# A change to a kernel

A Trainium2 kernel in raw Bass. Each change is traced through the code before it is run; then its result is given, and at the end why.

## The inputs

From the reference program:

~~~python
kernel_name = 'mk_macaron_d2_jaxref_r8_8a33c1'
~~~

The reference program's inputs, by name, type and shape:

~~~text
L0_attn_x: float32 [4, 512, 128]
L0_attn_in_proj_w: float32 [512, 128]
L0_attn_conv_w: float32 [256, 1, 4]
L0_attn_conv_b: float32 [256]
L0_attn_x_proj_w: float32 [33, 256]
L0_attn_dt_proj_w: float32 [256, 1]
L0_attn_dt_proj_b: float32 [256]
L0_attn_A_log: float32 [256, 16]
L0_attn_D: float32 [256]
L0_attn_out_proj_w: float32 [128, 256]
L0_ffn_w1_w: float32 [512, 128]
L0_ffn_w1_s: float32 [512]
L0_ffn_w2_w: float32 [512, 128]
L0_ffn_w2_s: float32 [512]
L0_ffn_h1_w: float32 [512, 512]
L0_ffn_h1_s: float32 [512]
L0_ffn_h2_w: float32 [512, 512]
L0_ffn_h2_s: float32 [512]
L0_ffn_w3_w: float32 [128, 512]
L0_ffn_w3_s: float32 [128]
L1_attn_Wq: float32 [128, 1024]
L1_attn_bq: float32 [1024]
L1_attn_Wkv: float32 [128, 256]
L1_attn_bkv: float32 [256]
L1_attn_Wo: float32 [1024, 128]
L1_ffn_gate_w: float32 [64, 128]
L1_ffn_gate_bias: float32 [64]
L1_ffn_Wg: float32 [64, 88, 128]
L1_ffn_Wu: float32 [64, 88, 128]
L1_ffn_Wd: float32 [64, 128, 88]
L1_ffn_Sg: float32 [176, 128]
L1_ffn_Su: float32 [176, 128]
L1_ffn_Sd: float32 [128, 176]
~~~

## The kernel

This version passes the check below. Parts that the changes do not touch are left out, as marked.

~~~python
from contextlib import ExitStack
import numpy as np
import concourse.bass as bass
from concourse import mybir
P = 128
T = 512
NB = 4
NT = T * NB
HID = 512
HC = HID // P
DS = 16
MC = 2
HEADS = 8
E, I = 64, 88
NG = 8
CH = E * I // P
PAIRS = CH // 2
NTT = NT // P
EPS = 1e-5
MASKED = 1e30
GONE = -3e38
F32 = mybir.dt.float32
F32R = mybir.dt.float32r
# ... lines 24 to 29 stand in the diff
NCOL = 75
R_GB, R_BV, NROW = 0, 64, 192
K_ID, K_MASK, K_PE, K_TIE, K_ID64, K_ID32, NCONST = 0, 128, 256, 768, 832, 896, 928
W_G, W_U, W_H1, W_H2, W_3, NW = 0, 512, 1024, 3072, 5120, 5632
M_IN, M_X, M_OUT, NM = 0, 512, 578, 834
A_Q, A_K, A_V, A_O, NA = 0, 1024, 1152, 1280, 2304
S_R, S_G, S_U, NS = 0, 64, 240, 416
def program(nc, d):
    ctx = ExitStack()
    with ctx:
        def keeper(stack):
            return lambda name, shape, dt=F32: stack.enter_context(nc.sbuf_tensor(name, shape, dt))
        def sem(name):
            return ctx.enter_context(nc.semaphore(name))
        sb = keeper(ctx)
        x = sb("x", [P, NT])
        with ExitStack() as s:
            m_h = keeper(s)("m_h", [P, 4, T])
            m_hc = keeper(s)("m_hc", [P, 4, T])
        xn_hi = sb("xn_hi", [P, NT], F32R)
        xn_lo = sb("xn_lo", [P, NT], F32R)
        ln_c = sb("ln_c", [P, NT])
        ln_t = sb("ln_t", [P, NT])
        cols = sb("cols", [P, NCOL])
        rows = sb("rows", [P, NROW])
        const = sb("const", [P, NCONST])
        mean_w = sb("mean_w", [P, P])
        rstd = sb("rstd", [P, NTT])
        unused = sb("unused", [P, 24])
        w3_half = sb("w3_half", [P, 1])
        neg_a = sb("neg_a", [P, MC * DS])
        with ExitStack() as layer:
            lb = keeper(layer)
            wh, wl = lb("wh", [P, NW], F32R), lb("wl", [P, NW], F32R)
            with ExitStack() as s:
                fb = keeper(s)
                w_raw = fb("w_raw", [P, NW])
                f_s = fb("f_s", [P, HC, T])
                f_h = fb("f_h", [P, HC, T])
                hid_hi = fb("hid_hi", [P, 3, HC, T], F32R)
                hid_lo = fb("hid_lo", [P, 3, HC, T], F32R)
            with ExitStack() as s:
                fb = keeper(s)
                m_raw = fb("m_raw", [P, 2 * T])
                dt_b = m_raw[:, :].rearrange("p (m t) -> p m t", m=MC)
# ... lines 75 to 82 stand in the diff
                du = fb("du", [P, MC, NT])
# ... lines 84 to 90 stand in the diff
            ah, al = lb("ah", [P, NA], F32R), lb("al", [P, NA], F32R)
            sh, sl = lb("sh", [P, NS], F32R), lb("sl", [P, NS], F32R)
            sd_h, sd_l = lb("sd_h", [I, 2, P], F32R), lb("sd_l", [I, 2, P], F32R)
            with ExitStack() as s:
                fb = keeper(s)
                a_raw = fb("a_raw", [P, NA])
                e_raw = fb("e_raw", [P, 2, 4, P])
                eh, el = fb("eh", [P, 2, 4, P], F32R), fb("el", [P, 2, 3, P], F32R)
                rwt = fb("rwt", [P, NT], F32R)
                s_raw = fb("s_raw", [P, NS])
                sd_raw = fb("sd_raw", [I, 2, P])
                r_s = fb("r_s", [P, NTT, E])
                r_c = fb("r_c", [P, NTT, E])
                r_t = fb("r_t", [P, NTT * E])
                r_u = fb("r_u", [P, NTT * E])
                r_small = fb("r_small", [P, 4, NTT * NG])
                rw_cat = fb("rw_cat", [P, NTT, 2, E])
                e_s = fb("e_s", [P, 4, T])
                e_p = fb("e_p", [P, 2, T])
                e_h = fb("e_h", [P, 4, T])
                e_hi = fb("e_hi", [P, 4, T], F32R)
                e_lo = fb("e_lo", [P, 4, T], F32R)
# ... lines 113 to 127 left out
        ps = ctx.enter_context(nc.psum_tensor("ps", [P, 8, T], F32))
        ident = const[:, K_ID:K_ID + P]
# ... lines 130 to 138 left out
        a_in, a_hi, a_lo = sem("a_in"), sem("a_hi"), sem("a_lo")
        class Signals:
            def __init__(self, sems, base):
                self.sems, self.base = sems, base
            def __getitem__(self, name):
                return self.sems[name]
            def __call__(self, name, n):
                return self.sems[name], self.base[name] + n
        def group(tag, counts, runs):
            sems = {n: sem(f"{tag}_{n}") for n in counts}
            primed.extend(sems.values())
            return [Signals(sems, {n: 1 + k * c for n, c in counts.items()}) for k in range(runs)]
        primed, primed_all = [], sem("primed_all")
        TILES = 2 * NB + CH * NB
        ROUTE_STEPS = 25
        LN = group("ln", dict.fromkeys("mean centred squared var dev inv diag spread normed xn_hi xn_lo".split(), NB), 6)
        F1, F2 = group("ffn", {"gate": 4 * NB, "up": 4 * NB, "silu": 4 * NB, "hidden": 4 * NB, "mid": 8 * NB, "gelu": 8 * NB,
                               "hid_hi": 12 * NB, "hid_lo": 12 * NB, "out": NB, "x_new": NB}, 2)
        E1, E2 = group("moe", {"raw_in0": 32 * PAIRS, "raw_in1": 32 * PAIRS, "small_in": 32, "small_hi": 2, "small_lo": 2,
                               "logits": 2, "scores": 2, "route": ROUTE_STEPS, "routed": 2, "rw_t": 4, "rwt": 4,
                               "spread": CH * NB, "w_hi": 2 * CH, "w_lo": 2 * CH, "x_new": NB}
# ... lines 160 to 167 stand in the diff
        block = ctx.enter_context(nc.Block())
        def end_phase(eng):
            eng.drain().then_inc(phase_end, 1)
        def start_phase(eng, k):
            eng.wait_ge(phase_end, 4 * k)
        def cut(b):
            return slice(b * T, (b + 1) * T)
        def mm3(pe, out, w_hi, w_lo, x_hi, x_lo, start, stop):
            pe.matmul(out, w_hi, x_hi, start=start, stop=False, skip_group_check=True)
            pe.matmul(out, w_hi, x_lo, start=False, stop=False, skip_group_check=True)
            return pe.matmul(out, w_lo, x_hi, start=False, stop=stop, skip_group_check=True)
        def split_hi(act, hi, full):
            return act.activation(hi, full, ACT.Identity)
        def split_lo(eng, lo, full, hi):
            return eng.tensor_tensor(lo, full, hi.bitcast(F32), ALU.subtract)
        loads = []
        def load_table(act, function):
            act.activation(unused[:, len(loads):len(loads) + 1], cols[:, C_EPS:C_EPS + 1], function)
            loads.append(function)
        def ln_pe(pe, L, between=lambda b: None):
            def mean(b):
# ... lines 189 to 215 left out
        def ln_dve(dve, L, between=lambda step: None):
# ... lines 217 to 219 left out
            def diagonal(b):
# ... lines 221 to 224 left out
                dve.scalar_tensor_tensor(ln_t[:, cut(b)].rearrange("p (t n) -> p t n", t=4), ident.unsqueeze(1).broadcast_to([P, 4, P]),
                                         float(P), r.unsqueeze(2).broadcast_to([P, 4, P]), ALU.mult, ALU.mult).then_inc(L["diag"], 1)
            def normalise(b):
                dve.wait_ge(*L("spread", b + 1))
                dve.tensor_tensor(ln_c[:, cut(b)], ln_c[:, cut(b)], ps[:, 4 + b, :], ALU.mult).then_inc(L["normed"], 1)
# ... lines 230 to 275 left out
        def one_mean(pe, L, blk, bank=MEAN_BANK):
            pe.matmul(ps[:, bank, :], mean_w[:, :], x[:, blk], start=True, stop=True).then_inc(L["mean"], 1)
        def one_var(pe, L, b, bank=VAR_BANK):
# ... lines 279 to 282 left out
        def one_spread(pe, L, b, bank=SPREAD_BANK):
            pe.wait_ge(*L("diag", b + 1))
            pe.matmul(ps[:, bank, :], mean_w[:, :], one_t, start=True, stop=True).then_inc(L["spread"], 1)
        def one_centre(dve, L, b, blk, bank=MEAN_BANK):
# ... lines 287 to 289 left out
        def one_diagonal(dve, L, b):
# ... lines 291 to 293 left out
            dve.scalar_tensor_tensor(one_t.rearrange("p (t n) -> p t n", t=4), ident.unsqueeze(1).broadcast_to([P, 4, P]),
                                     float(P), one_r.unsqueeze(2).broadcast_to([P, 4, P]), ALU.mult, ALU.mult).then_inc(L["diag"], 1)
        def one_normalise(dve, L, b, bank=SPREAD_BANK):
            dve.wait_ge(*L("spread", b + 1))
            dve.tensor_tensor(one_c, one_c, ps[:, bank, :], ALU.mult).then_inc(L["normed"], 1)
# ... lines 299 to 301 left out
        def one_deviation(act, L, b, bank=VAR_BANK):
# ... lines 303 to 320 left out
        def ffn_blocks(eng, block_):
            block_(0, cut(0), None, cut(1))
            with eng.Fori(1, NB - 1) as i:
                block_(i, bass.ds(i * T, T), bass.ds((i - 1) * T, T), bass.ds((i + 1) * T, T))
            block_(NB - 1, cut(NB - 1), cut(NB - 2), None)
        def ffn_pe(pe, S, L, N):
# ... lines 327 to 337 left out
            def block_(i, blk, before, following):
                for o in range(HC):
                    u = slice(W_U + o * P, W_U + (o + 1) * P)
                    if before is not None and o == 3:
                        pe.wait_ge(*S("x_new", i))
# ... lines 343 to 366 left out
                for k in range(HC):
# ... lines 368 to 370 left out
                    if following is not None and k < HC - 1:
                        if k == 0:
                            pe.wait_ge(*L("xn_lo", i + 2))
                        gate(following, k)
# ... lines 375 to 380 left out
        def ffn_act(act, S, N):
            def block_(i, blk, before, following):
# ... lines 383 to 398 left out
        def ffn_dve(dve, S, N):
            def split(i, layer_, o):
                q = 4 * layer_ + o
                dve.tensor_copy(hid_hi[:, layer_, o, :], f_h[:, o, :]).then_inc(S["hid_hi"], 1)
                dve.wait_ge(*S("hid_hi", 12 * i + q + 1))
                split_lo(dve, hid_lo[:, layer_, o, :], f_h[:, o, :], hid_hi[:, layer_, o, :]).then_inc(S["hid_lo"], 1)
            def block_(i, blk, before, following):
                for o in range(HC):
                    dve.wait_ge(*S("up", 4 * i + o + 1))
                    dve.wait_ge(*S("silu", 4 * i + o + 1))
                    dve.scalar_tensor_tensor(f_h[:, o, :], ps[:, 4 + o, :], cols[:, C_W2 + o:C_W2 + o + 1], f_s[:, o, :],
                                             ALU.mult, ALU.mult).then_inc(S["hidden"], 1)
                    dve.wait_ge(*S("hidden", 4 * i + o + 1))
                    split(i, 0, o)
                    if before is not None and o == 0:
                        one_centre(dve, N, i - 1, before)
                if before is not None:
                    one_diagonal(dve, N, i - 1)
                    one_normalise(dve, N, i - 1)
                for layer_ in (1, 2):
                    for o in range(HC):
                        dve.wait_ge(*S("gelu", 8 * i + 4 * (layer_ - 1) + o + 1))
                        split(i, layer_, o)
                dve.wait_ge(*S("out", i + 1))
                dve.scalar_tensor_tensor(x[:, blk], ps[:, 3, :], w3_half[:, :], x[:, blk], ALU.mult, ALU.add).then_inc(S["x_new"], 1)
            ffn_blocks(dve, block_)
        def ffn_pool(pool, N):
            with pool.Fori(0, NB - 1) as i:
# ... lines 427 to 433 stand in the diff
        def scan_blocks(eng, item, finish):
            for q in range(HEAD):
                item(0, cut(0), q, False)
            with eng.Fori(0, NB - 1) as i:
                blk, following = bass.ds(i * T, T), bass.ds((i + 1) * T, T)
                for q in range(HEAD, ITEMS):
                    item(i, blk, q, False)
                for q in range(HEAD):
                    item(i + 1, following, q, False)
                    finish(i, blk, q)
            for q in range(HEAD, ITEMS):
                item(NB - 1, cut(NB - 1), q, True)
            for q in range(HEAD):
                finish(NB - 1, cut(NB - 1), q)
        def mix_pe(pe, L):
            def in_proj(i, blk):
                after(pe, "conv", 6 * i)
                after(pe, "sz", 2 * i)
                for o in range(2 * MC):
                    w = slice(M_IN + o * P, M_IN + (o + 1) * P)
                    mm3(pe, ps[:, o, :], mh[:, w], ml[:, w], xn_hi[:, blk], xn_lo[:, blk], True, True)\
                        .then_inc(M["inproj"] if o < MC else M["zproj"], 1)
            def x_proj(i):
                for m in range(MC):
# ... lines 458 to 463 stand in the diff
                    last = mm3(pe, ps[:, 5, :], dtw_hi[:, m, :], dtw_lo[:, m, :], g_hi[:, m, :], g_lo[:, m, :], m == 0, m == MC - 1)
                last.then_inc(M["bcdt"], 1)
            one_mean(pe, L, cut(LAST))
            pe.wait_ge(*M("w_lo", 1))
            in_proj(0, cut(0))
            one_var(pe, L, LAST)
            one_spread(pe, L, LAST)
            pe.wait_ge(*M("dt_w", 2))
            pe.wait_ge(*L("xn_lo", NB))
            with pe.Fori(0, NB - 1) as i:
                in_proj(i + 1, bass.ds((i + 1) * T, T))
                x_proj(i)
# ... lines 476 to 485 stand in the diff
                if q + SPREAD_AHEAD < ITEMS:
# ... lines 487 to 496 stand in the diff
                pe.matmul(ps[:, 4 + m, :], ident, m_hc[:, q % DEEP, :], start=(n == 0), stop=(n == DS - 1),
                          skip_group_check=True).then_inc(M["y_sum"], 1)
            def finish(i, blk, q):
                if q == 4:
                    after(pe, "x_new", i)
                    for m in range(MC):
                        pe.wait_ge(*M("g_lo", 2 * i + m + 1))
                        w = slice(M_OUT + m * P, M_OUT + (m + 1) * P)
# ... lines 505 to 518 stand in the diff
                for m in range(MC):
                    act.wait_ge(*M("inproj", 2 * i + m + 1))
                    after(act, "xc", 2 * (i - 1) + m + 1)
                    act.activation(m_y[:, m, :], ps[:, m, :], ACT.Identity, scale=cols[:, C_CONV + 4 * m + 3:C_CONV + 4 * m + 4],
                                   bias=cols[:, C_CB + m:C_CB + m + 1]).then_inc(M["biased"], 1)
            def silus(i, blk, out, name, source, done, count):
                for m in range(MC):
# ... lines 526 to 535 stand in the diff
                                   bias=cols[:, C_DTB + m:C_DTB + m + 1]).then_inc(M["v"], 1)
            load_table(act, ACT.Silu)
# ... lines 538 to 550 stand in the diff
                act.activation(du[:, :, cut(b)], du[:, :, cut(b)], ACT.Exp).then_inc(M["e"], 1)
            for b in range(NB):
                act.wait_ge(*M("e", b + 1))
                act.activation(du[:, :, cut(b)], du[:, :, cut(b)], ACT.Ln, bias=1.0).then_inc(M["ln"], 1)
            act.wait_ge(*M("aexp", 2))
            def item(i, blk, q, last):
                n, m = q // MC, q % MC
                if q == 0:
                    act.wait_ge(*M("dt_b", i + 1))
# ... lines 560 to 569 stand in the diff
                    for m in range(MC):
                        act.wait_ge(*M("gated", 2 * i + m + 1))
                        split_hi(act, g_hi[:, m, :], m_y[:, m, :]).then_inc(M["g_hi"], 1)
            scan_blocks(act, item, finish)
        def mix_dve(dve):
            dve.wait_ge(*M("w_lo", 1))
            for half, (src, dst) in enumerate(((mh, dtw_hi), (ml, dtw_lo))):
                v = src[:, M_X:M_X + 66].rearrange("p (m c) -> p m c", m=MC)[:, :, 0:1].bitcast(F32)
                dve.tensor_copy(dst[:, :, :], v.broadcast_to([P, MC, P])).then_inc(M["dt_w"], 1)
            def conv(i):
                for m in range(MC):
                    dve.wait_ge(*M("biased", 2 * i + m + 1))
                    for s_, j in enumerate((2, 1, 0)):
                        back = 3 - j
                        after(dve, "conv", 6 * i + 3 * m + s_)
                        dve.scalar_tensor_tensor(m_y[:, m, back:T], ps[:, m, 0:T - back], cols[:, C_CONV + 4 * m + j:C_CONV + 4 * m + j + 1],
                                                 m_y[:, m, back:T], ALU.mult, ALU.add).then_inc(M["conv"], 1)
            def split(i, blk):
                for m in range(MC):
                    dve.wait_ge(*M("xc", 2 * i + m + 1))
                    after(dve, "bcdt", i)
                    dve.tensor_copy(g_hi[:, m, :], xc[:, m, blk]).then_inc(M["xc_hi"], 1)
                    dve.wait_ge(*M("xc_hi", 2 * i + m + 1))
                    split_lo(dve, g_lo[:, m, :], xc[:, m, blk], g_hi[:, m, :]).then_inc(M["xc_lo"], 1)
            def after_proj(i, blk):
                dve.wait_ge(*M("bc_hi", i + 1))
                split_lo(dve, bc[2 * DS:4 * DS, blk], ps[0:2 * DS, 4, :], bc[0:2 * DS, blk]).then_inc(M["bc_lo"], 1)
                dve.wait_ge(*M("v", 2 * i + 2))
                dve.scalar_tensor_tensor(du[:, :, blk], dt[:, :, blk], -1.0, dt[:, :, blk], ALU.mult, ALU.min).then_inc(M["nabs"], 1)
            conv(0)
            with dve.Fori(0, NB - 1) as i:
                blk = bass.ds(i * T, T)
                split(i, blk)
                conv(i + 1)
                after_proj(i, blk)
            split(NB - 1, cut(NB - 1))
            after_proj(NB - 1, cut(NB - 1))
            dve.wait_ge(*M("aexp", 1))
            dve.tensor_scalar(neg_a[:, :], neg_a[:, :], -1.0, None, ALU.mult).then_inc(M["aexp"], 1)
            def dt_copy(i, blk):
                dve.tensor_copy(dt_b, dt[:, :, blk]).then_inc(M["dt_b"], 1)
            def softplus_end(b):
                dve.wait_ge(*M("ln", b + 1))
                dve.scalar_tensor_tensor(dt[:, :, cut(b)], dt[:, :, cut(b)], 0.0, du[:, :, cut(b)], ALU.max, ALU.add).then_inc(M["dt"], 1)
            def dt_times_xc(b):
                dve.wait_ge(*M("dt", b + 1))
                dve.tensor_tensor(du[:, :, cut(b)], dt[:, :, cut(b)], xc[:, :, cut(b)], ALU.mult).then_inc(M["du"], 1)
            softplus_end(0)
            dve.wait_ge(*M("dt", 1))
            dt_copy(0, cut(0))
            dt_times_xc(0)
            def input_term(i, blk, q):
                n, m = q // MC, q % MC
                bank = ps[:, B_BANKS[q % DEEP], :]
                dve.wait_ge(*M("b_spread", 32 * i + q + 1))
                dve.tensor_tensor(bank, du[:, m, blk], bank, ALU.mult).then_inc(M["db"], 1)
            def item(i, blk, q, last):
                following = bass.ds((i + 1) * T, T)
                if q == ITEMS - 2 and not last:
                    dve.wait_ge(*M("da", 32 * i + ITEMS))
                    dt_copy(i + 1, following)
                if q + 1 < ITEMS:
                    input_term(i, blk, q + 1)
                elif not last:
                    input_term(i + 1, following, 0)
                dve.wait_ge(*M("da", 32 * i + q + 1))
                dve.wait_ge(*M("db", 32 * i + q + 1))
                after(dve, "hc", 32 * i + q + 1 - DEEP)
                dve.tensor_tensor_scan(m_h[:, q % DEEP, :], m_da[:, q % DEEP, :], ps[:, B_BANKS[q % DEEP], :], 0.0,
                                       ALU.mult, ALU.add).then_inc(M["h"], 1)
                if isinstance(i, int) and i == 0 and q < HEAD:
# ... lines 641 to 643 left out
                        dt_times_xc(q // 2 + 1)
                    if q == HEAD - 1:
                        dve.wait_ge(*M("du", NB))
            def finish(i, blk, q):
                if q == 1:
                    for m in range(MC):
                        dve.wait_ge(*M("y_sum", 32 * i + 31 + m))
                        dve.scalar_tensor_tensor(m_y[:, m, :], xc[:, m, blk], cols[:, C_D + m:C_D + m + 1], ps[:, 4 + m, :],
                                                 ALU.mult, ALU.add).then_inc(M["ylin"], 1)
                if q == 2:
                    for m in range(MC):
                        dve.wait_ge(*M("ylin", 2 * i + m + 1))
                        dve.tensor_tensor(m_y[:, m, :], m_y[:, m, :], sz[:, m, blk], ALU.mult).then_inc(M["gated"], 1)
                if q == 4:
                    for m in range(MC):
                        dve.wait_ge(*M("g_hi", 2 * i + m + 1))
                        split_lo(dve, g_lo[:, m, :], m_y[:, m, :], g_hi[:, m, :]).then_inc(M["g_lo"], 1)
                if q == 7:
                    dve.wait_ge(*M("out", i + 1))
                    dve.tensor_tensor(x[:, blk], x[:, blk], ps[:, 6, :], ALU.add).then_inc(M["x_new"], 1)
            dve.wait_ge(*M("du", 1))
# ... lines 665 to 680 stand in the diff
        def moe_pe(pe, S, L, last_block):
            def logits(b):
                if S is E1 and b == 0:
                    pe.wait_ge(*S("small_lo", 1))
                if not last_block and b == 0:
                    pe.wait_ge(*L("centred", NB))
                pe.wait_ge(*L("xn_lo", b + 1))
                for t in range(4 * b, 4 * b + 4):
                    tt = slice(t * P, (t + 1) * P)
                    r = slice(S_R, S_R + E)
                    out = ps[:, t // 8, (t % 8) * E:(t % 8 + 1) * E]
                    pe.matmul(out, xn_hi[:, tt], sh[:, r], start=True, stop=False, skip_group_check=True)
                    pe.matmul(out, xn_hi[:, tt], sl[:, r], start=False, stop=False, skip_group_check=True)
                    last = pe.matmul(out, xn_lo[:, tt], sh[:, r], start=False, stop=True, skip_group_check=True)
                if b % 2 == 1:
                    last.then_inc(S["logits"], 1)
            if last_block:
                one_mean(pe, L, cut(LAST))
                logits(0)
                one_var(pe, L, LAST)
                logits(1)
# ... lines 702 to 709 left out
            def gate_up(t, gh, gl, uh, ul, b, rows_):
                pe.wait_ge(*S("silu", t))
                mm3(pe, ps[0:rows_, 4, :], gh, gl, xn_hi[:, cut(b)], xn_lo[:, cut(b)], True, True).then_inc(S["gate"], 1)
                pe.wait_ge(*S("gated", t))
# ... lines 714 to 762 left out
            with pe.Fori(0, PAIRS - 1) as i:
# ... lines 764 to 770 left out
        def moe_act(act, S):
            act.wait_ge(*S("small_in", 32))
            act.activation(sh[:, :], s_raw[:, :], ACT.Identity).then_inc(S["small_hi"], 1)
            act.activation(sd_h[:, :, :], sd_raw[:, :, :], ACT.Identity).then_inc(S["small_hi"], 1)
        def moe_act_tiles(act, S, attention):
# ... lines 776 to 780 left out
            def gate_up_high(i, c, read):
                act.wait_ge(*S(f"raw_in{c}", 32 * i + 32))
                act.wait_ge(*S("spread", read))
                act.activation(eh[:, c, 1:4, :], e_raw[:, c, 1:4, :], ACT.Identity).then_inc(S["w_hi"], 1)
            def down_high(i, c, read):
                act.wait_ge(*S("down", read))
                act.activation(eh[:, c, 0, :], e_raw[:, c, 0, :], ACT.Identity).then_inc(S["w_hi"], 1)
            def silu(t, buf, rows_):
                act.wait_ge(*S("gate", t + 1))
                if not (isinstance(t, int) and t < 4):
                    act.wait_ge(*S("gated", t - 3))
                act.activation(e_s[0:rows_, buf, :], ps[0:rows_, 4, :], ACT.Silu).then_inc(S["silu"], 1)
            def high(t, buf, rows_):
                act.wait_ge(*S("gated" if rows_ == I else "weighted", t + 1))
# ... lines 795 to 808 left out
            for g in range(4):
                act.wait_ge(*S("rw_t", g + 1))
                act.activation(rwt[:, cut(g)], ps[:, 6 + g % 2, :], ACT.Identity).then_inc(S["rwt"], 1)
# ... lines 812 to 825 left out
            with act.Fori(0, PAIRS - 1) as i:
# ... lines 827 to 833 left out
        def moe_pool_tiles(pool, S, attention):
# ... lines 835 to 861 left out
            with pool.Fori(0, PAIRS - 1) as i:
                pair(i, False)
            pair(PAIRS - 1, True)
        def moe_dve(dve, S):
            def shared_gate(t):
# ... lines 867 to 870 left out
                dve.tensor_tensor(e_h[0:I, t % 4, :], e_s[0:I, t % 4, :], ps[0:I, 5, :], ALU.mult).then_inc(S["gated"], 1)
# ... lines 872 to 887 left out
            bias = rows[:, R_GB:R_GB + E].unsqueeze(1).broadcast_to([P, NTT, E])
# ... lines 889 to 901 left out
            one = [s_.unsqueeze(2) for s_ in small]
# ... lines 903 to 908 left out
            other = g3.unsqueeze(2).broadcast_to([P, NTT, NG, NG])
            own = g3.unsqueeze(3).broadcast_to([P, NTT, NG, NG])
            t4 = r_t[:, :].rearrange("p (t g k) -> p t g k", g=NG, k=NG)
            tie = const[:, K_TIE:K_TIE + E].unsqueeze(1).broadcast_to([P, NTT, E])
# ... lines 913 to 915 left out
            step(dve.scalar_tensor_tensor(u3, t3, 0.0, tie, ALU.is_equal, ALU.mult))
# ... lines 917 to 919 left out
            step(dve.tensor_tensor(c8, c8, small[1].unsqueeze(2).broadcast_to([P, NGT, 8]), ALU.mult))
# ... lines 921 to 928 left out
            step(dve.scalar_tensor_tensor(u3, t3, GONE, r_s[:, :, :], ALU.is_equal, ALU.mult))
# ... lines 930 to 933 left out
            step(dve.scalar_tensor_tensor(t3, u3, 2.5, total.unsqueeze(2).broadcast_to([P, NTT, E]), ALU.mult, ALU.mult))
# ... lines 935 to 938 left out
            def gate(t, buf, rows_):
# ... lines 940 to 942 left out
                dve.tensor_tensor(e_p[0:rows_, buf % 2, :], e_s[0:rows_, buf, :], ps[0:rows_, 5, :], ALU.mult).then_inc(S["gated"], 1)
                dve.wait_ge(*S("gated", t + 1))
                dve.wait_ge(*S("h_lo", t - 3))
            with dve.Fori(0, PAIRS) as i:
                for j in range(PER):
# ... lines 948 to 950 left out
                    dve.tensor_tensor(e_h[:, j % 4, :], e_p[:, j % 2, :], ps[:, 6 + j % 2, :], ALU.mult).then_inc(S["weighted"], 1)
            for b in range(NB):
                dve.wait_ge(*S("down", SHARED + PER * (PAIRS - 1) + NB + b + 1))
                dve.scalar_tensor_tensor(x[:, cut(b)], ps[:, b, :], 0.5, x[:, cut(b)], ALU.mult, ALU.add).then_inc(S["x_new"], 1)
        def moe_load_small(sp, S):
            sp.dma_start(s_raw[:, :], d["l1_small"]).then_inc(S["small_in"], 16)
            sp.dma_start(sd_raw[:, :, :], d["sd"]).then_inc(S["small_in"], 16)
        def moe_load(sp, S):
            def chunk(i, c):
                sp.dma_start(e_raw[:, c, 0:3, :], d["experts"][bass.ds(2 * i + c, 1)].rearrange("a p k n -> p (a k) n"))\
                    .then_inc(S[f"raw_in{c}"], 16)
                sp.dma_start(e_raw[:, c, 3, :], d["pick"][bass.ds(2 * i + c, 1)].rearrange("a p n -> p (a n)"))\
# ... lines 963 to 965 left out
            with sp.Fori(0, PAIRS - 1) as i:
                for c in range(2):
                    sp.wait_ge(*S("w_lo", 4 * i + 2 * c + 2))
# ... lines 969 to 985 left out
        def att_pe(pe, L):
# ... lines 987 to 1052 left out
            def out_proj(i, h):
                pe.wait_ge(*A("o_lo", 8 * i + h + 1))
                if h == 0:
                    pe.wait_ge(*A("x_new", i))
# ... lines 1057 to 1059 left out
            def heads(i, last):
                blk, following = bass.ds(i * T, T), bass.ds((i + 1) * T, T)
                for h in range(HEADS):
# ... lines 1063 to 1067 left out
                    elif h == HEADS - 2 and not last:
                        k_proj(i + 1, following)
                    elif not last:
                        q_proj(i + 1, following, 0)
# ... lines 1072 to 1078 left out
                if not last:
                    q_proj(i + 1, following, 1)
# ... lines 1081 to 1098 left out
            with pe.Fori(0, NB - 1) as i:
                heads(i, False)
            heads(NB - 1, True)
        def att_act(act):
# ... lines 1103 to 1106 left out
            def v_high(i):
                act.wait_ge(*A("v32", i + 1))
                act.wait_ge(*A("o", 8 * i))
                act.activation(v_hi[:, :, :].rearrange("p t n -> p (t n)"), kv32[:, 1, :], ACT.Identity).then_inc(A["v_hi"], 1)
# ... lines 1111 to 1123 left out
            def output(i, h):
# ... lines 1125 to 1127 left out
                act.activation(o32[:, :], ps[:, 6, :], ACT.Identity).then_inc(A["o32"], 1)
# ... lines 1129 to 1131 left out
            def heads(i, last):
                for h in range(HEADS):
# ... lines 1134 to 1136 left out
                    for unit, (_, part, n, _) in enumerate(PT_UNITS):
                        act.wait_ge(*A("pt", 3 * (8 * i + h) + unit + 1))
                        act.wait_ge(*A("o", 8 * i + h))
                        act.activation(pt_hi[:, part, 0:n], pt_psum(unit), ACT.Identity).then_inc(A["pt_hi"], 1)
                    if h < HEADS - 2:
                        q_high(i, h + 2)
                    elif h == HEADS - 1 and not last:
# ... lines 1144 to 1155 left out
            with act.Fori(0, NB - 1) as i:
                heads(i, False)
            heads(NB - 1, True)
        def att_dve(dve, L):
            dve.tensor_copy(idr[:, :], ident).then_inc(A["mask"], 1)
            dve.tensor_copy(maskr[:, :], const[:, K_MASK:K_MASK + P]).then_inc(A["mask"], 1)
            pe_t = const[:, K_PE:K_PE + T]
            dve.tensor_scalar(k_add[:, :], pe_t, cols[:, C_BK:C_BK + 1], -SCALE, ALU.add, ALU.mult).then_inc(A["k_add"], 1)
            dve.wait_ge(*A("k_add", 1))
            def k_full(i):
                dve.wait_ge(*A("kp", i + 1))
                dve.wait_ge(*A("k_lo", i))
                dve.scalar_tensor_tensor(kv32[:, 0, :], ps[:, 5, :], -SCALE, k_add[:, :], ALU.mult, ALU.add).then_inc(A["k32"], 1)
            def v_full(i):
                dve.wait_ge(*A("vp", i + 1))
                dve.wait_ge(*A("v_lo", i))
                dve.tensor_tensor(kv32[:, 1, :].rearrange("p (t n) -> p t n", t=4), ps[:, 0, :].rearrange("p (t n) -> p t n", t=4),
                                  rows[:, R_BV:R_BV + P].unsqueeze(1).broadcast_to([P, 4, P]), ALU.add).then_inc(A["v32"], 1)
# ... lines 1174 to 1184 left out
            def normalise(i, h):
                g = 8 * i + h
                for half, tiles in enumerate(((3, 2), (0, 1))):
# ... lines 1188 to 1191 left out
                    for r in tiles:
                        n = P * (r + 1)
                        dve.tensor_scalar(p32[:, r, 0:n], p32[:, r, 0:n], st[:, h % 2, 2, r:r + 1], None, ALU.mult).then_inc(A["pn"], 1)
            def heads(i, last):
                blk = bass.ds(i * T, T) if not last else cut(i)
                for h in range(HEADS):
# ... lines 1198 to 1200 left out
                    elif h == HEADS - 2 and not last:
                        k_full(i + 1)
                    elif not last:
# ... lines 1204 to 1214 left out
                dve.tensor_tensor(x[:, blk], x[:, blk], ps[:, 7, :], ALU.add).then_inc(A["x_new"], 1)
# ... lines 1216 to 1220 left out
            with dve.Fori(0, NB - 1) as i:
                heads(i, False)
            heads(NB - 1, True)
        def att_pool(pool):
# ... lines 1225 to 1237 left out
            def heads(i, last):
                for h in range(HEADS):
# ... lines 1240 to 1243 left out
                    elif h == HEADS - 1 and not last:
                        k_low(i + 1)
                        q_low(i + 1, 0)
                    if h == 1 and not last:
                        pool.wait_ge(*A("vp", i + 1))
                        pool.tensor_copy(xb_hi[:, :], xn_hi[:, bass.ds((i + 1) * T, T)].bitcast(F32)).then_inc(A["xb_hi"], 1)
                    if h == 3 and not last:
                        pool.tensor_copy(xb_lo[:, :], xn_lo[:, bass.ds((i + 1) * T, T)].bitcast(F32)).then_inc(A["xb_lo"], 1)
                o_low(i, HEADS - 1)
                if not last:
                    v_low(i + 1)
                    q_low(i + 1, 1)
            k_low(0)
            q_low(0, 0)
            v_low(0)
            q_low(0, 1)
            with pool.Fori(0, NB - 1) as i:
                heads(i, False)
            heads(NB - 1, True)
        FFN_CUTS = (W_G, W_H1, W_H2, NW)
        @block.sync
        def _(sp):
            sp.dma_start(x[:, 0:T], d["x"][:, 0:T]).then_inc(loaded, 16)
            sp.dma_start(cols[:, :], d["cols"]).then_inc(loaded, 16)
            sp.dma_start(const[:, 0:P], d["const"][:, 0:P]).then_inc(loaded, 16)
            sp.dma_start(x[:, T:NT], d["x"][:, T:NT]).then_inc(loaded, 16)
            for k in range(3):
                w = slice(FFN_CUTS[k], FFN_CUTS[k + 1])
                sp.dma_start(w_raw[:, w], d["ffn"][:, w]).then_inc(ffn_in[k], 16)
            sp.dma_start(const[:, P:NCONST], d["const"][:, P:NCONST]).then_inc(loaded_late, 16)
            sp.dma_start(rows[:, :], d["rows"]).then_inc(loaded_late, 16)
# ... lines 1275 to 1280 stand in the diff
            sp.dma_start(a_raw[:, :], d["attn"]).then_inc(a_in, 16)
            moe_load(sp, E1)
            start_phase(sp, 5)
            moe_load(sp, E2)
            for b in range(NB):
                sp.wait_ge(*E2("x_new", b + 1))
                sp.dma_start(d["out"][:, cut(b)], x[:, cut(b)]).then_inc(stored, 16)
            sp.wait_ge(stored, 16 * NB)
        @block.tensor
        def _(pe):
            pe.wait_ge(primed_all, 1)
            pe.wait_ge(ones_set, 1)
            pe.wait_ge(loaded, 64)
            ffn_pe(pe, F1, LN[0], LN[1])
            end_phase(pe)
            start_phase(pe, 1)
            mix_pe(pe, LN[1])
            end_phase(pe)
            start_phase(pe, 2)
            ffn_pe(pe, F2, LN[2], LN[3])
            end_phase(pe)
# ... lines 1302 to 1350 left out
        def _(dve):
# ... lines 1352 to 1354 left out
            dve.tensor_scalar(w3_half[:, :], cols[:, C_W3:C_W3 + 1], 0.5, None, ALU.mult).then_inc(ones_set, 1)
# ... lines 1356 to 1382 left out
            start_phase(dve, 4)
            ln_dve(dve, LN[4])
            att_dve(dve, LN[4])
            end_phase(dve)
            start_phase(dve, 5)
            ln_dve(dve, LN[5])
            moe_dve(dve, E2)
            end_phase(dve)
        @block.gpsimd
        def _(pool):
            for signal in primed:
                pool.sem_inc(signal, 1)
            pool.sem_inc(primed_all, 1)
            ln_pool(pool, LN[0])
            pool.wait_ge(w_hi_c, 1)
            split_lo(pool, wl[:, W_H2:NW], w_raw[:, W_H2:NW], wh[:, W_H2:NW]).then_inc(w_split_c, 1)
            pool.wait_ge(*M("raw_in", 16))
            pool.tensor_copy(mh[:, :], m_raw[:, 0:NM]).then_inc(M["w_hi"], 1)
            pool.wait_ge(*M("w_hi", 1))
            split_lo(pool, ml[:, :], m_raw[:, 0:NM], mh[:, :]).then_inc(M["w_lo"], 1)
            ffn_pool(pool, LN[1])
# ... lines 1404 to 1411 stand in the diff
            start_phase(pool, 2)
            ln_pool(pool, LN[2])
            ffn_pool(pool, LN[3])
            end_phase(pool)
            start_phase(pool, 3)
            moe_pool(pool, E1)
            one_low(pool, LN[3], LAST, cut(LAST))
            moe_pool_tiles(pool, E1, True)
            end_phase(pool)
            start_phase(pool, 4)
            ln_pool(pool, LN[4])
            att_pool(pool)
            end_phase(pool)
            start_phase(pool, 5)
            ln_pool(pool, LN[5])
            moe_pool_tiles(pool, E2, False)
            end_phase(pool)
def constants():
    k = np.zeros((P, NCONST), np.float32)
    p = np.arange(P)
    k[:, K_ID:K_ID + P] = np.eye(P)
# ... lines 1433 to 1439 left out
    k[:2 * 2 * DS, K_ID32:K_ID32 + 2 * DS] = p[:2 * 2 * DS, None] % 32 == np.arange(2 * DS)[None, :]
# ... lines 1441 to 1443 left out
def kernel(**a):
# ... lines 1445 to 1451 left out
        return v.reshape(-1, P).T
    arrays = {
        "x": a[m + "x"].reshape(NT, P).T,
        "ffn": np.concatenate([a[f + "w1_w"].T, a[f + "w2_w"].T, chunks(a[f + "h1_w"].T), chunks(a[f + "h2_w"].T),
                               chunks(a[f + "w3_w"].T)], axis=1),
        "mixer": np.concatenate([a[m + "in_proj_w"].T, chunks(a[m + "x_proj_w"].T), chunks(a[m + "out_proj_w"].T)], axis=1),
        "attn": np.concatenate([a[t + "Wq"], a[t + "Wkv"], chunks(a[t + "Wo"])], axis=1),
        "l1_small": np.concatenate([a[r + "gate_w"].T, a[r + "Sg"].T, a[r + "Su"].T], axis=1),
        "sd": a[r + "Sd"].T.reshape(2, I, P).transpose(1, 0, 2),
        "experts": np.stack([a[r + "Wd"].transpose(0, 2, 1).reshape(CH, P, P),
                             a[r + "Wg"].reshape(CH, P, P).transpose(0, 2, 1),
                             a[r + "Wu"].reshape(CH, P, P).transpose(0, 2, 1)], axis=2),
        "cols": np.concatenate(
            [column(a[f + n]) for n in ("w1_s", "w2_s", "h1_s", "h2_s", "w3_s")]
            + [a[m + "conv_w"].reshape(MC, P, 4).transpose(1, 0, 2).reshape(P, -1), column(a[m + "conv_b"]),
               column(a[m + "dt_proj_w"].reshape(-1)), column(a[m + "dt_proj_b"]), column(a[m + "D"]),
               a[m + "A_log"].reshape(MC, P, DS).transpose(1, 0, 2).reshape(P, -1),
               column(a[t + "bq"]), column(a[t + "bkv"][:P]), np.zeros((P, 1), np.float32)], axis=1),
        "rows": np.concatenate([np.broadcast_to(a[r + "gate_bias"], (P, E)), np.broadcast_to(a[t + "bkv"][P:], (P, P))], axis=1),
    }
    arrays["const"], arrays["pick"] = constants()
# ... lines 1473 to 1478 stand in the diff
    return np.ascontiguousarray(got.T).reshape(NB, T, P)
~~~

## The check

Each version is built for the chip and then run in the instruction-level simulator with its race detector on. The run must end, and the outputs must be finite and agree with the reference within bounds. A version can fail by a data race, a semaphore race, a deadlock, NaN or inf, wrong values, a read of memory that it has not written, or a refusal by the build. The simulator fills memory that was never written with NaN and refuses most reads of bytes that still belong to an earlier tile.

## Change 1, to the kernel above

~~~diff
--- before.py
+++ after.py
@@ -24,6 +24,7 @@
 ACT = mybir.ActivationFunctionType
 ALU = mybir.AluOpType
 AX = mybir.AxisListType.X
+C_RING = 4
 C_W1, C_W2, C_H1, C_H2, C_W3 = 0, 4, 8, 12, 16
 C_CONV, C_CB, C_DTW, C_DTB, C_D = 17, 25, 27, 29, 31
 C_ALOG, C_BQ, C_BK, C_EPS = 33, 65, 73, 74
@@ -75,8 +76,9 @@
                 mh, ml = fb("mh", [P, NM], F32R), fb("ml", [P, NM], F32R)
                 dtw_hi = fb("dtw_hi", [P, MC, P], F32R)
                 dtw_lo = fb("dtw_lo", [P, MC, P], F32R)
-                sel_bc = fb("sel_bc", [P, 2 * DS, P], F32R)
+                sel_bc = fb("sel_bc", [P, DS, P], F32R)
                 bc = fb("bc", [P, NT], F32R)
+                bc_f = fb("bc_f", [2 * DS, 2, T])
                 xc = fb("xc", [P, MC, NT])
                 sz = fb("sz", [P, MC, NT])
                 dt = fb("dt", [P, MC, NT])
@@ -84,7 +86,7 @@
                 g_hi = fb("g_hi", [P, MC, T], F32R)
                 g_lo = fb("g_lo", [P, MC, T], F32R)
                 m_y = fb("m_y", [P, MC, T])
-                m_c = fb("m_c", [P, 2, T])
+                m_c = fb("m_c", [P, C_RING, T])
                 m_da = ln_t[:, :].rearrange("p (k t) -> p k t", k=4)
         with ExitStack() as layer:
             lb = keeper(layer)
@@ -160,8 +162,8 @@
                        | dict.fromkeys("gate up silu gated weighted h_hi h_lo down".split(), TILES), 2)
         M, = group("mix", dict.fromkeys((
             "raw_in w_hi w_lo dt_w sel_set inproj zproj biased conv xc sz xc_hi xc_lo bcdt "
-            "bc_hi bc_lo v nabs e ln dt du b_spread c_spread da db h c_copy hc y_sum ylin "
-            "gated g_hi g_lo out x_new aexp bc_zero dt_b").split(), 0), 1)
+            "bc_hi bc_lo bc_full v nabs e ln dt du b_spread da db h hc y_sum ylin "
+            "gated g_hi g_lo out x_new aexp dt_b c_out c_in0 c_in1 c_in2 c_in3").split(), 0), 1)
         A, = group("att", dict.fromkeys((
             "mask k_add xb_hi xb_lo kp vp k32 k_hi k_lo v32 v_hi v_lo qp q32 q_hi q_lo s "
             "min p inv pn pt pt_hi pt_lo o o32 o_hi o_lo y x_new").split(), 0), 1)
@@ -427,7 +429,7 @@
                 one_low(pool, N, i, bass.ds(i * T, T))
         ITEMS, HEAD = DS * MC, 8
         DEEP = 4
-        B_BANKS, C_BANK, SPREAD_AHEAD = (0, 1, 3, 7), 2, 3
+        B_BANKS, SPREAD_AHEAD = (0, 1, 3, 7), 3
         def after(eng, name, n):
             if not isinstance(n, int) or n > 0:
                 eng.wait_ge(*M(name, n))
@@ -458,6 +460,7 @@
                     pe.wait_ge(*M("xc_lo", 2 * i + m + 1))
                     if m == 0:
                         after(pe, "bc_lo", i)
+                        after(pe, "bc_full", i)
                         after(pe, "v", 2 * i)
                     w = slice(M_X + 33 * m + 1, M_X + 33 * m + 33)
                     mm3(pe, ps[0:2 * DS, 4, :], mh[:, w], ml[:, w], g_hi[:, m, :], g_lo[:, m, :], m == 0, m == MC - 1)
@@ -476,10 +479,7 @@
             x_proj(NB - 1)
             def spread_b(i, blk, q):
                 after(pe, "h", 32 * i + q + 1 - DEEP)
-                pe.matmul(ps[:, B_BANKS[q % DEEP], :], sel_bc[:, q // MC, :], bc[:, blk], start=True, stop=True).then_inc(M["b_spread"], 1)
-            def spread_c(i, blk, n):
-                after(pe, "c_copy", 16 * i + n)
-                pe.matmul(ps[:, C_BANK, :], sel_bc[:, DS + n, :], bc[:, blk], start=True, stop=True).then_inc(M["c_spread"], 1)
+                pe.matmul(ps[:, B_BANKS[q % DEEP], :], sel_bc[0:4 * DS, q // MC, :], bc[0:4 * DS, blk], start=True, stop=True).then_inc(M["b_spread"], 1)
             def item(i, blk, q, last):
                 n, m = q // MC, q % MC
                 following = bass.ds((i + 1) * T, T)
@@ -487,10 +487,6 @@
                     spread_b(i, blk, q + SPREAD_AHEAD)
                 elif not last:
                     spread_b(i + 1, following, q + SPREAD_AHEAD - ITEMS)
-                if m == 0 and n + 1 < DS:
-                    spread_c(i, blk, n + 1)
-                elif m == 0 and not last:
-                    spread_c(i + 1, following, 0)
                 if n == 0:
                     after(pe, "ylin", 2 * i + m - 1)
                 pe.wait_ge(*M("hc", 32 * i + q + 1))
@@ -505,14 +501,13 @@
                         last = mm3(pe, ps[:, 6, :], mh[:, w], ml[:, w], g_hi[:, m, :], g_lo[:, m, :], m == 0, m == MC - 1)
                     last.then_inc(M["out"], 1)
             pe.wait_ge(*M("sel_set", 1))
-            pe.wait_ge(*M("bc_zero", 1))
             pe.wait_ge(*M("conv", 6 * NB))
             pe.wait_ge(*M("sz", 2 * NB))
             pe.wait_ge(*M("bc_lo", NB))
+            pe.wait_ge(*M("bc_full", NB))
             pe.wait_ge(*M("v", 2 * NB))
             for q in range(SPREAD_AHEAD):
                 spread_b(0, cut(0), q)
-            spread_c(0, cut(0), 0)
             scan_blocks(pe, item, finish)
         def mix_act(act):
             def before_conv(i):
@@ -526,10 +521,12 @@
                     act.wait_ge(*M(done, count * (i * MC + m + 1)))
                     act.wait_ge(phase_end, 4)
                     act.activation(out[:, m, blk], source[:, m, :], ACT.Silu).then_inc(M[name], 1)
-            def after_proj(i, blk):
+            def after_proj(i, blk, slot):
                 act.wait_ge(*M("bcdt", i + 1))
                 act.wait_ge(phase_end, 4)
                 act.activation(bc[0:2 * DS, blk], ps[0:2 * DS, 4, :], ACT.Identity).then_inc(M["bc_hi"], 1)
+                after(act, "c_out", 16 * (i - 1))
+                act.activation(bc_f[:, slot, :], ps[0:2 * DS, 4, :], ACT.Identity).then_inc(M["bc_full"], 1)
                 for m in range(MC):
                     act.wait_ge(phase_end, 4)
                     act.activation(dt[:, m, blk], ps[:, 5, :], ACT.Identity, scale=cols[:, C_DTW + m:C_DTW + m + 1],
@@ -538,13 +535,13 @@
             before_conv(0)
             silus(0, cut(0), sz, "sz", ps[:, MC:2 * MC, :], "zproj", 1)
             silus(0, cut(0), xc, "xc", m_y, "conv", 3)
-            with act.Fori(0, NB - 1) as i:
-                blk, following = bass.ds(i * T, T), bass.ds((i + 1) * T, T)
+            for i in range(NB - 1):
+                blk, following = cut(i), cut(i + 1)
                 before_conv(i + 1)
                 silus(i + 1, following, sz, "sz", ps[:, MC:2 * MC, :], "zproj", 1)
-                after_proj(i, blk)
+                after_proj(i, blk, i % 2)
                 silus(i + 1, following, xc, "xc", m_y, "conv", 3)
-            after_proj(NB - 1, cut(NB - 1))
+            after_proj(NB - 1, cut(NB - 1), 1)
             act.activation(neg_a[:, :], cols[:, C_ALOG:C_ALOG + MC * DS], ACT.Exp).then_inc(M["aexp"], 1)
             for b in range(NB):
                 act.wait_ge(*M("nabs", b + 1))
@@ -560,10 +557,6 @@
                 after(act, "h", 32 * i + q + 1 - DEEP)
                 act.activation(m_da[:, q % DEEP, :], dt_b[:, m, :], ACT.Exp,
                                scale=neg_a[:, m * DS + n:m * DS + n + 1]).then_inc(M["da"], 1)
-                if m == 1:
-                    act.wait_ge(*M("c_spread", 16 * i + n + 1))
-                    after(act, "hc", 32 * i + 2 * n - 2)
-                    act.activation(m_c[:, n % 2, :], ps[:, C_BANK, :], ACT.Identity).then_inc(M["c_copy"], 1)
             def finish(i, blk, q):
                 if q == 3:
                     after(act, "out", i)
@@ -665,16 +658,27 @@
             input_term(0, cut(0), 0)
             scan_blocks(dve, item, finish)
         def mix_pool(pool):
-            pool.tensor_copy(sel_bc[:, :, :], const[:, K_ID32:K_ID32 + 2 * DS].unsqueeze(2).broadcast_to([P, 2 * DS, P]))\
+            pool.tensor_copy(sel_bc[:, :, :], const[:, K_ID32:K_ID32 + DS].unsqueeze(2).broadcast_to([P, DS, P]))\
                 .then_inc(M["sel_set"], 1)
             def item(i, blk, q, last):
                 n = q // MC
                 pool.wait_ge(*M("h", 32 * i + q + 1))
                 if q % MC == 0:
-                    pool.wait_ge(*M("c_copy", 16 * i + n + 1))
+                    pool.wait_ge(*M(f"c_in{n % C_RING}", 16 * (DS // C_RING * i + n // C_RING + 1)))
                 after(pool, "y_sum", 32 * i + q + 1 - DEEP)
-                pool.tensor_tensor(m_hc[:, q % DEEP, :], m_h[:, q % DEEP, :], m_c[:, n % 2, :], ALU.mult).then_inc(M["hc"], 1)
+                pool.tensor_tensor(m_hc[:, q % DEEP, :], m_h[:, q % DEEP, :], m_c[:, n % C_RING, :], ALU.mult).then_inc(M["hc"], 1)
             scan_blocks(pool, item, lambda i, blk, q: None)
+        def mix_load_c(sp):
+            c_rows = d["c_rows"]
+            for b in range(NB):
+                sp.wait_ge(*M("bc_full", b + 1))
+                sp.dma_start(c_rows[:, cut(b)], bc_f[DS:2 * DS, b % 2, :]).then_inc(M["c_out"], 16)
+            for b in range(NB):
+                sp.wait_ge(*M("c_out", 16 * (b + 1)))
+                for n in range(DS):
+                    if DS * b + n >= C_RING:
+                        sp.wait_ge(*M("hc", MC * (DS * b + n + 1 - C_RING)))
+                    sp.dma_start(m_c[:, n % C_RING, :], c_rows[n:n + 1, cut(b)].broadcast_to([P, T])).then_inc(M[f"c_in{n % C_RING}"], 16)
         SHARED = 2 * NB
         PER = 2 * NB
         AHEAD = 3
@@ -1275,6 +1279,7 @@
             sp.wait_ge(primed_all, 1)
             sp.wait_ge(w_split, 4)
             sp.dma_start(m_raw[:, 0:NM], d["mixer"]).then_inc(M["raw_in"], 16)
+            mix_load_c(sp)
             start_phase(sp, 2)
             moe_load_small(sp, E1)
             start_phase(sp, 3)
@@ -1404,8 +1409,6 @@
             end_phase(pool)
             start_phase(pool, 1)
             pool.wait_ge(loaded_late, 32)
-            pool.memset(bc[4 * DS:P, :].bitcast(F32), 0.0).then_inc(M["bc_zero"], 1)
-            pool.wait_ge(*M("bc_zero", 1))
             one_low(pool, LN[1], LAST, cut(LAST))
             mix_pool(pool)
             end_phase(pool)
@@ -1473,6 +1476,7 @@
     arrays = {f"in_{k}": np.ascontiguousarray(v) for k, v in arrays.items()}
     nc = bacc.Bacc("TRN2", target_bir_lowering=False, num_devices=1)
     d = {k[3:]: nc.dram_tensor(k, v.shape, F32, kind="ExternalInput").ap() for k, v in arrays.items()}
+    d["c_rows"] = nc.dram_tensor("c_rows", (DS, NT), F32).ap()
     d["out"] = nc.dram_tensor("out", (P, NT), F32, kind="ExternalOutput").ap()
     program(nc, d)
     got = run_bass_kernel_spmd(nc, [arrays], core_ids=[0]).results[0]["out"]
~~~

### Trace

1. The diff in order.
 - `C_RING = 4`, a new constant.
 - `sel_bc` goes from `[P, 32, P]` to `[P, 16, P]`; new `bc_f` `[32, 2, T]`; `m_c` goes from 2 to 4 slots.
 - Signals: `c_spread`, `c_copy`, `bc_zero` go; `bc_full`, `c_out`, `c_in0..3` come.
 - `C_BANK` (bank 2) goes.
 - `x_proj` waits on `bc_full`; `spread_b` contracts over 64 partitions; `spread_c` and its calls go.
 - PE start of scan: the `bc_zero` wait goes, a `bc_full` wait comes.
 - Act `after_proj` gains a slot, a `c_out` wait and a second read of bank 4 into `bc_f`; the Fori becomes a Python loop; the `m_c` copy goes.
 - Pool copies 16 selectors, waits `c_in`, reads `m_c[:, n % 4]`; the `bc` memset goes.
 - SP gains `mix_load_c`, through a new DRAM tensor `c_rows`.

2. Space and aliasing. `sel_bc` frees 16*128*4 = 8192 bytes per partition; `bc_f` adds 2*512*4 = 4096 and `m_c` adds 4096. The net is zero, though tensors between them move. The moved buffers from `bc` to `dt`, and the start of `du`, overlay FFN memory. Act's writes of `xc`, `sz`, `dt`, `bc`, `bc_f` follow `act.wait_ge(phase_end, 4)`. SP writes `m_c` only after `bc_full`, hence after that same wait. Closed.

3. Does `spread_b` still give B? The constant is `p % 32 == col` over 64 rows; column n below 16 picks rows n and 32+n, which are B hi and B lo. `bc[0:64]` is written by act (0..31) and by `split_lo` (32..63), and PE waits `bc_lo` at NB. Rows 64..127 are no longer read, so dropping the memset with both of its waits leaves no unwritten read. C sits in rows 16..31, and `bc_f[DS:2 * DS, ...]` takes exactly those. Values agree.

4. The ring `m_c`. SP's block 0 issues n = 0..3 with no `hc` wait, n = 4 waits hc 2*(4+1-4) = 2, which is both items of n = 0. Block 1, n = 0 waits hc 2*13 = 26, both items of block 0's n = 12. Last: block 3, n = 15 waits 2*(63+1-4) = 120. Pool for block i waits `c_in{n%4}` at 16*(4*i + n//4 + 1): 16 for n = 0, 32 for n = 4, 256 for the last. Each slot's next load is issued only after pool consumed the previous one, so each `c_in` semaphore has a single DMA in flight. The odd item of each pair relies on the wait of the even item in front of it. Closed.

5. Could the roundtrip deadlock? SP DMA 0 needs `bc_full` 1, which act gives without a `c_out` wait. Act i = 2 needs `c_out` 16, and DMA 0 has then been issuable since i = 0. Act i = 3 needs 32, from DMAs 0 and 1. SP's later `hc` waits need only the scan, which needs loads already issued. SP is not among the engines shown calling `end_phase`. No cycle.

6. `bc_full` and bank 4 against PE. `x_proj(i)` writes bank 4 again after `after(pe, "bc_full", i)`, and the scan's y sums there start after `bc_full` NB. Closed for PE.

7. Bank 4 against VectorE. Act does `activation(bc[0:2 * DS, blk], ps[0:2 * DS, 4, :])` incrementing `bc_hi`, then reads the same bank and quadrant again for `bc_full`. VectorE waits only `bc_hi` i+1 before `split_lo(... ps[0:2 * DS, 4, :] ...)`. Nothing orders these two reads. The Trainium skill's page on PSUM says that a ScalarE read and a VectorE read of one bank and quadrant at once raise a collision on the chip. Both accesses are reads, so no bytes are contested, and whether they overlap depends on timing: VectorE does `conv(i + 1)` between `split` and `after_proj`, so it may arrive late. This is a real hazard, but one that a checker of conflicting writes would not report.

8. The semaphore `c_out`. SP's first loop:
 `sp.wait_ge(*M("bc_full", b + 1))`, then `sp.dma_start(c_rows[:, cut(b)], bc_f[DS:2 * DS, b % 2, :]).then_inc(M["c_out"], 16)`.
 Does anything finish DMA 0 before DMA 1 is issued? Act i = 1 runs `after(act, "c_out", 16 * (i - 1))` with argument 0, which emits no wait. SP itself does not wait on `c_out` in that loop. So `bc_full` 2 can come, and DMA 1 start, while DMA 0 is in flight, both adding to one semaphore.

9. Who waits on partial counts? Act i = 2 waits `c_out` 16 (17 with the primed 1) before overwriting slot 0. Those 16 may be part DMA 0 and part DMA 1. DMA 2 needs that act write, but DMA 1 needs nothing from DMA 0. Each store covers 16 partitions and so runs on up to 16 engines that finish independently. The Trainium skill's DMA page gives this case: two DMAs in flight sharing one semaphore let a wait pass before the earlier one has landed, and asks for one semaphore per in-flight slot. Act may thus overwrite `bc_f` slot 0 while DMA 0 still reads it.

10. The second SP loop repeats it. It waits `c_out` 16*(b+1) for b = 0 after all four stores were issued; stores 2 and 3 may also be in flight. The wait for 16 then guards the read of `c_rows[n:n+1, cut(0)]`. Only b = 3, at 64, is a full total. Sharing one issuing queue does not help, since that page says completion is not FIFO per issuing engine.

11. Is this a form found in the printed passing code? `small_in` waits 32 of 32, `stored` waits 16*NB, `raw_in{c}` waits whole pairs before the next issue, `ffn_in[k]` is one per chunk. None shown accepts a partial count with two DMAs in flight, so `c_out` is new in kind.

12. Remaining operands. The broadcast source `c_rows[n:n+1, ...].broadcast_to([P, T])` repeats a source, which the DMA page permits; the destination is named once. `bc_f[DS:2 * DS, ...]` starts at partition 16 but only a DMA reads it there; act writes it from partition 0. The 64-row contraction starts at partition 0. Pool's `m_h`, `m_c`, `m_hc` are all SBUF.

13. Weighing. Values, counts, space and progress close. Two faults remain: the unordered reads of bank 4 (step 7), dependent on timing and on read-read pairs being reported, and `c_out`, whose waits different increments can meet on the code as written at act i = 2 and i = 3 and SP b = 0..2. The latter is structural and ranks first. The forecast is a semaphore race on `c_out`, with a bank 4 conflict as the next likeliest report.

Verdict before the run: it fails with a semaphore race (chance of passing: 14 in 100).

### Result

The version failed with a data race.

~~~text
PsumBankConflict: PSUM bank conflict (core 0): DVE READ(ps) and the earlier Activation READ(ps) both use PSUM bank 4, partitions 0-31, and nothing orders them: the earlier instruction is Activation instruction #97 and engine DVE is only synchronized with Activation instructions through #96.
Prior Instruction I-4380 : ACT Activation out=[dt.float32@bc_f_set:[[1024, 32], [1, 512]]] in=[dt.float32@ps_set+2048:[[4096, 32], [1, 512]], 0, 1, 0] func=ActivationFunctionType.Identity  update:S[mix_bc_full]++1
Current Instruction I-6486 : DVE TensorTensor out=[dt.float32r@bc_set:R[DVE_tmp_6493][[2048, 32], [1, 512]]] in=[dt.float32@ps_set+2048:[[4096, 32], [1, 512]], dt.float32@bc_set:R[DVE_tmp_6487][[2048, 32], [1, 512]]] op=AluOpType.subtract  update:S[mix_bc_lo]++1
~~~

## Trying a fix

Step 7 found it: Activation #97 updates mix_bc_full while reading bank 4, partitions 0-31; the DVE subtract knows #96, the bc_hi copy. VectorE must also wait for bc_full. Steps 8-10 name the other missing order, between stores on c_out; SP must finish each before the next.

~~~diff
--- before.py
+++ after.py
@@ -587,4 +587,5 @@
             def after_proj(i, blk):
                 dve.wait_ge(*M("bc_hi", i + 1))
+                dve.wait_ge(*M("bc_full", i + 1))
                 split_lo(dve, bc[2 * DS:4 * DS, blk], ps[0:2 * DS, 4, :], bc[0:2 * DS, blk]).then_inc(M["bc_lo"], 1)
                 dve.wait_ge(*M("v", 2 * i + 2))
@@ -673,4 +674,5 @@
             for b in range(NB):
                 sp.wait_ge(*M("bc_full", b + 1))
+                sp.wait_ge(*M("c_out", 16 * b))
                 sp.dma_start(c_rows[:, cut(b)], bc_f[DS:2 * DS, b % 2, :]).then_inc(M["c_out"], 16)
             for b in range(NB):
~~~

VectorE now reads bank 4 only after both ScalarE reads. Store b is issued only at c_out 16*b, so its increments follow those that every partial wait counts. ScalarE needs stores 0 and 1 only for i = 2 and 3, which leaves no cycle. No space changes. The remaining risk is a hidden fault in the c_rows round trip or the c_in ring, which recount cleanly. Chance of passing: 86 in 100.

The patched version passed the check.

The run confirms that the patched order passes; it was not run on a chip. The patch cures the bank conflict. No run tested the `c_out` wait alone, so its need rests on the code and the DMA page, not on a run. That wait gives up any overlap between stores, including stores 0 and 1, which use different slots of `bc_f`; one semaphore per slot would keep it. The retained `bc_hi` wait is redundant, since `bc_full` follows it on ScalarE.

## Why change 1 failed

The deciding rule is in the message and on the Trainium skill's PSUM page: two engines on one bank and quadrant collide, reads against reads included. In the kernel before the change, the `bc_hi` read was Act's last read of bank 4 for the block, so VectorE's wait for it sufficed.

On a chip. The harm comes where the reads overlap: that page measures error status 1004 and wrong data for colliding ScalarE and VectorE reads. The last block invites overlap, since no `conv` separates `split(NB - 1, ...)` from `after_proj(NB - 1, ...)`; not run.

The trace in hindsight. Step 7 found the exact pair, then discounted it as "one that a checker of conflicting writes would not report". That limit on the checker was assumed: the printed check sets none, and the PSUM page that the step cited includes reads against reads. The pair deserved the first rank: the missing order does not depend on timing, and VectorE and ScalarE meet it in block 0, before ScalarE's first `c_out` wait at i = 2. Step 7 also leaned on `conv(i + 1)` delaying VectorE, overlooking the last block, which has none. Step 13 then ranked the pair second.

The fault of steps 8 to 10, `c_out` shared by stores in flight, stands by the DMA page, but the first run stopped on the bank conflict and no run showed it. In the patched version SP issues store b only after `c_out` has counted all earlier stores, so a later store's increments are ordered after those that a partial wait counts.

To carry over. When a change adds a second read of a PSUM bank behind an existing signal, check that every access of another engine to that bank and quadrant is ordered either before or after the new read, even if all accesses are reads. An access that has to come after must wait for the new read's signal or for a later one that follows it.
